# A change to a kernel

A Trainium2 kernel in raw Bass. Each change is traced through the code before it is run; then its result is given, and at the end why.

## The inputs

From the reference program:

~~~python
kernel_name = 'mk_macaron_d1_jaxref_r8_a5b7fc'
~~~

The reference program's inputs, by name, type and shape:

~~~text
L0_attn_x: float32 [1, 1024, 256]
L0_attn_Wq: float32 [256, 256]
L0_attn_Wk: float32 [256, 256]
L0_attn_Wv: float32 [256, 256]
L0_attn_Wo: float32 [256, 256]
L0_attn_norm_w: float32 [256]
L0_ffn_gate_w: float32 [16, 256]
L0_ffn_sgate_w: float32 [1, 256]
L0_ffn_w13: float32 [16, 352, 256]
L0_ffn_w2: float32 [16, 256, 176]
L0_ffn_shared_gate_up_w: float32 [1408, 256]
L0_ffn_shared_down_w: float32 [256, 704]
~~~

## The kernel

This version passes the check below. Parts that the changes do not touch are left out, as marked.

~~~python
from contextlib import ExitStack
import numpy as np
import concourse.bass as bass
from concourse import mybir
F32 = mybir.dt.float32
F32R = mybir.dt.float32r
I32 = mybir.dt.int32
ALU = mybir.AluOpType
ACT = mybir.ActivationFunctionType
AX = mybir.AxisListType
P = 128
N = 1024
D = 256
KD = D // P
HALF = 512
NE, TOPK = 16, 4
FE, FS = 176, 704
GRP = 16
NJ = -(-(NE * FE + FS) // P)
LAST = P // 2
assert NE * FE + FS == (NJ - 1) * P + LAST
NG = NJ * P // GRP
WC = 2 * KD * P + D
NC = NE + 1
NT = N // P
CH = 64
NH = 2
LN_EPS, RMS_EPS = 1e-5, 1e-6
UNITS = 2 * NJ
TURN = 8
NM = UNITS // TURN
LAG = 7
# ... lines 33 to 40 stand in the diff
    shape[axis] = n
    return a.broadcast_to(shape)
def macaron(nc, xT, wffn, wgate, wkqv, woT, normw, consts, out):
    ctx = ExitStack()
    def sb(name, shape, dt=F32):
        return ctx.enter_context(nc.sbuf_tensor(name, shape, dt))
    def sem(name):
        return ctx.enter_context(nc.semaphore(name))
    with ctx:
        ps = ctx.enter_context(nc.psum_tensor("ps", [P, 8, HALF], F32))
        coef_dram = nc.dram_tensor("coef_groups", [NG, N], F32, kind="Internal").ap()
        cst = sb("cst", [P, C_ALL])
        X = sb("X", [P, KD, N])
        XN = sb("XN", [P, KD, N])
        XH = sb("XH", [P, KD, N], F32R)
        XL = sb("XL", [P, KD, N], F32R)
        WR = sb("WR", [P, NJ, WC])
        WH = [sb(f"WH{p}", [P, WC], F32R) for p in range(2)]
        WL = [sb(f"WL{p}", [P, WC], F32R) for p in range(2)]
        WG = sb("WG", [P, KD, NC])
        WA = sb("WA", [P, KD, 3 * D])
        WO = sb("WO", [P, NH, D])
        nw = sb("nw", [P, NH])
        eps_ln = sb("eps_ln", [P, 1])
        eps_rms = sb("eps_rms", [P, 1])
        one = sb("one", [P, 1])
        zeros = sb("zeros", [P, HALF], mybir.dt.bfloat16)
        mean_of = sb("mean_of", [P, P])
        ar = sb("ar", [P, 15 * HALF])
        def area(at, n):
            return ar[:, at:at + n]
        Dv = sb("Dv", [P, NQ, KD, QUART])
        Sq = [area(q * HALF, HALF).rearrange("p (k n) -> p k n", k=KD) for q in range(NQ)]
        Lv = [area(4 * HALF + q * QUART, QUART) for q in range(NQ)]
        Rs = [area(6 * HALF + q * QUART, QUART) for q in range(NQ)]
        STAT_BANK = (4, 6, 5, 7)
        CB = [area(2 * p * HALF, N) for p in range(2)]
        Sg = [area((4 + h) * HALF, HALF) for h in range(2)]
        Hu = [area((6 + i) * HALF, HALF) for i in range(TURN)]
        Hf = [Dv[:, h, :, :].rearrange("p k n -> p (k n)") for h in range(2)]
        HH = [sb(f"HH{h}", [P, HALF], F32R) for h in range(2)]
        HL = [sb(f"HL{h}", [P, HALF], F32R) for h in range(2)]
        lg = sb("lg", [P, NT, NE])
        pe_ = sb("pe_", [P, NT, NE])
        pr = sb("pr", [P, NT, NE])
        m8 = sb("m8", [P, NT, 8])
        t1 = sb("t1", [P, NT])
        t2 = sb("t2", [P, NT])
        sgt = sb("sgt", [P, NT])
        gt = sb("gt", [P, NT, NE])
# ... lines 91 to 120 stand in the diff
        s_cb = [sem(f"s_cb{p}") for p in range(2)]
        s_set = sem("s_set")
        s_mean, s_d, s_sq, s_var, s_ln, s_rs, s_xn, s_xh, s_xl, s_xr = (
            sem(n) for n in "s_mean s_d s_sq s_var s_ln s_rs s_xn s_xh s_xl s_xr".split())
        s_lg, s_lgc, s_ex, s_sgx, s_coef, s_ct, s_cts, s_chain = (
# ... lines 126 to 134 stand in the diff
            if isinstance(v, int) and v <= 0:
                return
            eng.wait_ge(s, v)
        def half(h):
            return slice(h * HALF, (h + 1) * HALF)
        def quarter(q):
            return slice(q * QUART, (q + 1) * QUART)
        def static(x, value=None):
            return isinstance(x, int) and value in (None, x)
        W2 = slice(2 * KD * P, WC)
        def w1(j):
            return slice(0, KD * P) if static(j, NJ - 1) else slice(0, 2 * KD * P)
        def is_last(u):
            return static(u) and u >= UNITS - 2
        def rows(u):
            return slice(P - LAST, P) if is_last(u) else slice(0, P)
        def split_buffers(u, h):
            if static(u) and u >= UNITS - 4:
                return [a[:, u % 2, half(u // 2 % 2)] for a in (XH, XL)]
            return [a[h][:, :] for a in (HH, HL)]
        def kv_bank(c):
            return (ps[:, 2, NH * P:2 * NH * P] if c == 0 else ps[:, 7, 0:NH * P]).rearrange("p (h n) -> p h n", h=NH)
        def turns(eng, body, last):
            body(0)
            with eng.Fori(1, last) as m:
                body(m)
            body(last)
        def ffn_turn(f, m, k, split_h, split_w1, split_w2):
            if k % 2 == 0 and not (static(m, NM - 1) and k == TURN - 2) and not (static(m, 0) and k == 0):
                split_w1(f, TURN // 2 * m + k // 2 + 1, (k // 2 + 1) % 2)
            if not static(m, 0) or k >= SPLIT:
                split_h(TURN * m + k - SPLIT, k % 2)
            if k % 2 == 1 and (not static(m, 0) or k >= SPLIT - 1):
# ... lines 168 to 176 left out
        def _(sp):
            def load_w(j, p):
                sp.dma_start(WR[:, bass.ds(j, 1), :], wffn[bass.ds(j, 1), :, :].rearrange("a p n -> p a n")).then_inc(s_wr[p], 16)
            def load_cb(j, p):
                src = coef_dram[bass.ds(j * (P // GRP), P // GRP), :]
                sp.dma_start(CB[p], spread(src, 1, GRP)).then_inc(s_cb[p], 16)
            for q in range(NQ):
                sp.dma_start(X[:, :, quarter(q)], xT[:, :, quarter(q)]).then_inc(s_xin[q], 16)
            sp.dma_start(WG[:, :, :], wgate).then_inc(s_wg, 16)
            for j in range(RUN):
# ... lines 187 to 189 left out
                if j == 1:
                    sp.dma_start(cst[:, :], consts).then_inc(s_cst, 16)
# ... lines 192 to 194 left out
            for f in range(2):
                sp.wait_ge(s_cts, f + 1)
                er = NE * (FE // GRP)
                rows = coef_dram[0:er, :].rearrange("(e r) n -> e r n", r=FE // GRP)
                sp.dma_start(rows, spread(cT[0:NE, :], 1, FE // GRP)).then_inc(s_cg, 16)
                sp.dma_start(coef_dram[er:NG, :].rearrange("(a r) n -> a r n", a=1),
                             spread(cT[NE:NC, :], 1, NG - er)).then_inc(s_cg, 16)
# ... lines 202 to 220 left out
            for q in range(NQ):
                sp.wait_ge(s_xr, 2 * NQ + q + 1)
                sp.dma_start(out[:, :, quarter(q)], X[:, :, quarter(q)]).then_inc(s_out, 16)
            sp.wait_ge(s_out, 16 * NQ)
        @block.tensor
        def _(pe):
            def keep_warm(n, bank):
                for _ in range(n):
                    pe.matmul(ps[:, bank, :], zeros[:, 0:P], zeros[:, :], start=True, stop=True)
            def stat(q, of_squares):
                for k in range(KD):
                    x = Sq[q][:, k, :] if of_squares else X[:, k, quarter(q)]
                    mm = pe.matmul(ps[:, STAT_BANK[q], 0:QUART], mean_of[:, :], x, start=k == 0, stop=k == KD - 1)
                mm.then_inc(s_var if of_squares else s_mean, 1)
            def mean(c, q):
                if c == 0:
                    pe.wait_ge(s_xin[q], 16)
                else:
                    pe.wait_ge(s_xr, NQ * (c - 1) + q + 1)
                stat(q, False)
            def var(c, q):
                pe.wait_ge(s_sq, NQ * c + q + 1)
# ... lines 243 to 254 left out
            def logit(f, t):
                if t == 0 and f == 0:
                    pe.wait_ge(s_wg, 16)
                pe.wait_ge(s_xn, 2 * NQ * f + t * P // QUART + 1)
                for k in range(KD):
                    mm = pe.matmul(ps[:, 0, t * NC:(t + 1) * NC], XN[:, k, t * P:(t + 1) * P], WG[:, k, :],
                                   start=k == 0, stop=k == KD - 1)
                if t == NT - 1:
                    mm.then_inc(s_lg, 1)
            def turn_coefs(f):
# ... lines 265 to 267 left out
                for t in range(NT):
                    mm = pe.transpose(ps[0:NC, 1 + t // 4, (t % 4) * P:(t % 4 + 1) * P], cf[:, t, :], ident)
                mm.then_inc(s_ct, 1)
            def clear(f):
                pe.wait_ge(s_cts, f + 1)
                for bank in range(4):
                    pe.matmul(ps[:, bank, :], zeros[:, 0:P], zeros[:, :], start=True, stop=False, skip_group_check=True)
            def first(f, u, j, p, h):
                if static(u) and u < 2:
                    pe.wait_ge(s_xl, 2 * f * NQ + 2 * h + 2)
# ... lines 278 to 280 left out
                for what, bank, done, freed in layers[:1] if is_last(u) else layers:
                    wait(pe, freed, UNITS * f + u - 1)
                    n = 0
                    for w, x in ((WH, XH), (WH, XL), (WL, XH)):
                        for k in range(KD):
                            col = (what * KD + k) * P
                            mm = pe.matmul(ps[:, bank + h, :], w[p][:, col:col + P], x[:, k, half(h)],
                                           start=n == 0, stop=n == 5)
                            if n == 5:
                                mm.then_inc(done, 1)
                            n += 1
                            if static(u, 0) and 6 * what + n <= NT:
                                logit(f, 6 * what + n - 1)
            def second(f, u, j, p, h, stop):
# ... lines 295 to 298 left out
                if is_last(u):
                    passes = ((WH, hh, slice(0, P)), (WL, hh, rows(u)))
                else:
                    passes = ((WH, hh, slice(0, P)), (WH, hl, slice(0, P)), (WL, hh, slice(0, P)))
                for n, (w, x, r) in enumerate(passes):
                    for k in range(KD):
                        col = 2 * KD * P + k * P
                        mm = pe.matmul(ps[:, 2 * h + k, :], w[p][r, col:col + P], x[r, :], start=False,
                                       stop=stop and n == len(passes) - 1, skip_group_check=True)
                mm.then_inc(s_l2, 1)
            def ffn(f):
                def late(m, k):
                    second(f, TURN * m + k, TURN // 2 * m + k // 2, k // 2 % 2, k % 2,
                           static(m, NM - 1) and k >= TURN - 2)
                def turn(m):
                    for k in range(TURN):
                        first(f, TURN * m + k, TURN // 2 * m + k // 2, k // 2 % 2, k % 2)
                        if static(m, 0) and k == 2:
                            turn_coefs(f)
                        if static(m, 0) and k == LAG:
                            clear(f)
                        if not static(m, 0) or k >= LAG:
                            late(m, k - LAG)
                turns(pe, turn, NM - 1)
                for k in range(TURN - LAG, TURN):
# ... lines 324 to 370 stand in the diff
                    wait(pe, a_sm, t + 1)
                    wait(pe, a_s1, t + 1)
                    wait(pe, a_ow, t)
                    for h in range(NH):
                        pe.matmul(ps[:, 1, h * P:(h + 1) * P], Va[p][:, h * P:(h + 1) * P], SM[p][:, h * P:(h + 1) * P],
# ... lines 376 to 395 stand in the diff
                        step(2 * m + p, p)
                def product(q):
# ... lines 398 to 404 stand in the diff
                    for d in range(KD):
                        for k in range(NH):
                            mm = pe.matmul(ps[:, Y_BANK[q], d * QUART:(d + 1) * QUART], WO[:, k, d * P:(d + 1) * P],
                                           OT[:, k, quarter(q)], start=k == 0, stop=k == NH - 1)
# ... lines 409 to 416 stand in the diff
                        mm = pe.matmul(ps[:, SS_BANK[q], 0:QUART], mean_of[:, :], Os[q][:, k, :], start=k == 0, stop=k == NH - 1)
                    mm.then_inc(f_ss, 1)
# ... lines 419 to 430 stand in the diff
                outputs(NT - 1, 1)
                rms(2)
                mean(2, 0)
                product(3)
                mean(2, 1)
                rms(3)
            for f in range(2):
                norm_stats(2 * f, 2 * f)
                ffn(f)
                if f == 0:
                    norm_stats(1)
                    attention()
        @block.scalar
        def _(act):
            def norm_scale(c):
                def square(q):
                    act.wait_ge(s_d, NQ * c + q + 1)
                    act.activation(Sq[q], Dv[:, q, :, :], ACT.Square).then_inc(s_sq, 1)
                def scale(q):
                    act.wait_ge(s_var, NQ * c + q + 1)
                    act.activation(Lv[q], ps[:, STAT_BANK[q], 0:QUART], ACT.Ln, bias=eps_ln[:, :]).then_inc(s_ln, 1)
                    act.wait_ge(s_ln, NQ * c + q + 1)
                    act.activation(Rs[q], Lv[q], ACT.Exp, scale=-0.5).then_inc(s_rs, 1)
                def high(q):
                    act.wait_ge(s_xn, NQ * c + q + 1)
                    act.activation(XH[:, :, quarter(q)], XN[:, :, quarter(q)], ACT.Copy).then_inc(s_xh, 1)
                for q in range(2):
                    square(q)
                for q in range(2):
                    scale(q)
# ... lines 461 to 463 left out
                if c == 0:
                    split_w1(0, 0, 0)
                for q in range(2, NQ):
                    scale(q)
                for q in range(2, NQ):
                    high(q)
            def split_w(f, j, p, cols, freed, count, done):
                if f == 0:
                    act.wait_ge(s_wr[p], 16 * (j // 2 + 1) if static(j) else 8 * (j - p) + 16)
                wait(act, freed, count)
                w = WR[:, bass.ds(j, 1), cols].rearrange("p a n -> p (a n)")
                act.activation(WH[p][:, cols], w, ACT.Copy).then_inc(done, 1)
            def split_w1(f, j, p):
                split_w(f, j, p, w1(j), s_u, (UNITS - 2) * f + 2 * j - 2, s_w1h)
            def split_w2(f, j, p):
                split_w(f, j, p, W2, s_l2, UNITS * f + 2 * j - 2, s_w2h)
            def router(f):
                split_w1(f, 1, 1)
                act.wait_ge(s_lgc, f + 1)
                act.activation(pe_[:, :, :], lg[:, :, :], ACT.Exp).then_inc(s_ex, 1)
                sgate = ps[:, 0, 0:NT * NC].rearrange("p (t c) -> p t c", c=NC)[:, :, NE]
                act.activation(sgt[:, :], sgate, ACT.Exp, scale=-1.0).then_inc(s_sgx, 1)
            def ffn(f):
                def silu(u, h):
                    wait(act, s_g, UNITS * f + u + 1)
                    wait(act, s_hu, UNITS * f + u - 1)
                    gate = slice(0, LAST) if is_last(u) else rows(u)
                    act.activation(Sg[h][rows(u), :], ps[gate, 4 + h, :], ACT.Silu).then_inc(s_si, 1)
                def high(u, h):
                    wait(act, s_tc, UNITS * f + u + 1)
                    if static(u) and u >= UNITS - 4:
                        wait(act, s_g, UNITS * (f + 1))
                    else:
                        wait(act, s_l2, UNITS * f + u - 1)
                    act.activation(split_buffers(u, h)[0][rows(u), :], Hf[h][rows(u), :], ACT.Copy).then_inc(s_hh, 1)
                def turn(m):
                    for k in range(TURN):
                        if static(m, NM - 1):
                            ffn_turn(f, m, k, high, split_w1, split_w2)
# ... lines 503 to 509 stand in the diff
                ffn_tail(f, high, split_w2)
            def attention():
                for k in range(KD):
                    if k == 0:
                        act.wait_ge(s_l2, UNITS)
                        act.wait_ge(s_wa, 48)
# ... lines 516 to 565 stand in the diff
                def square(q):
                    act.wait_ge(a_ow, NT // NQ * (q + 1))
                    act.activation(Os[q], OT[:, :, quarter(q)], ACT.Square).then_inc(f_sq, 1)
                def rms(q):
                    act.wait_ge(f_ss, q + 1)
# ... lines 571 to 582 stand in the diff
                square(3)
                for q in range(1, NQ):
                    rms(q)
            act.preload_act_table_set("natural_log_exp_and_others")
            act.wait_ge(s_set, 1)
            norm_scale(0)
            router(0)
            ffn(0)
            act.preload_act_table_set("natural_log_exp_and_others")
            attention()
            norm_scale(2)
            router(1)
            ffn(1)
        @block.gpsimd
        def _(pool):
            def ffn(f):
                def weigh(m, k):
# ... lines 600 to 604 left out
                    pool.tensor_tensor(Hf[h], Hu[k], CB[p][:, half(h)], ALU.mult).then_inc(s_tc, 1)
                def turn(m):
                    for k in range(TURN):
                        weigh(m, k)
                turn(0)
                with pool.Fori(1, NM) as m:
                    turn(m)
            def attention():
# ... lines 613 to 623 stand in the diff
                turn(0)
                with pool.Fori(1, NT // 2) as m:
                    turn(m)
            ffn(0)
            attention()
            ffn(1)
        @block.vector
        def _(dve):
            chain = [0]
            def link(ins):
                chain[0] += 1
                ins.then_inc(s_chain, 1)
                dve.wait_ge(s_chain, chain[0])
            def over_k(a):
                return spread(a, 1, KD)
            def centre(c, q):
                dve.wait_ge(s_mean, NQ * c + q + 1)
                dve.tensor_tensor(Dv[:, q, :, :], X[:, :, quarter(q)], over_k(ps[:, STAT_BANK[q], 0:QUART]),
                                  ALU.subtract).then_inc(s_d, 1)
            def norm(c, begun=0):
                def scale(q):
                    dve.wait_ge(s_rs, NQ * c + q + 1)
                    dve.wait_ge(s_d, NQ * c + q + 1)
                    dve.tensor_tensor(XN[:, :, quarter(q)], Dv[:, q, :, :], over_k(Rs[q]), ALU.mult).then_inc(s_xn, 1)
                def low(q):
                    dve.wait_ge(s_xh, NQ * c + q + 1)
                    dve.tensor_tensor(XL[:, :, quarter(q)], XN[:, :, quarter(q)], XH[:, :, quarter(q)].bitcast(F32),
                                      ALU.subtract).then_inc(s_xl, 1)
                for q in range(begun, 2):
                    centre(c, q)
                scale(0)
                centre(c, 2)
                scale(1)
# ... lines 657 to 665 left out
            def split_w(f, j, p, cols, high, done):
                wait(dve, high, NJ * f + j + 1)
                w = WR[:, bass.ds(j, 1), cols].rearrange("p a n -> p (a n)")
                dve.tensor_tensor(WL[p][:, cols], w, WH[p][:, cols].bitcast(F32), ALU.subtract).then_inc(done, 1)
            def split_w1(f, j, p):
                split_w(f, j, p, w1(j), s_w1h, s_w1l)
# ... lines 672 to 675 left out
            def hidden(f, m, k):
# ... lines 677 to 682 left out
                dve.tensor_tensor(Hu[k][rows(u), :], ps[rows(u), up, :], Sg[h][rows(u), :], ALU.mult).then_inc(s_hu, 1)
            def router(f):
# ... lines 685 to 699 left out
                dve.tensor_reduce(t1[:, :], gt[:, :, :], AX.X, ALU.add)
                link(dve.tensor_copy(cs[0][:, :, NE:2 * NE], eq[:, :, :]))
                a = 0
                for shift in (1, 2, 4, 8):
                    link(dve.tensor_tensor(cs[1 - a][:, :, NE:2 * NE], cs[a][:, :, NE:2 * NE],
                                           cs[a][:, :, NE - shift:2 * NE - shift], ALU.add))
                    a = 1 - a
                hidden(f, 0, 0)
                link(dve.tensor_tensor(lg[:, :, :], cs[a][:, :, NE:2 * NE], experts(t1[:, :]), ALU.add))
                link(dve.scalar_tensor_tensor(pe_[:, :, :], lg[:, :, :], float(TOPK), eq[:, :, :], ALU.is_le, ALU.mult))
                link(dve.tensor_tensor(gt[:, :, :], gt[:, :, :], pe_[:, :, :], ALU.add))
                dve.tensor_tensor(cf[:, :, 0:NE], pr[:, :, :], gt[:, :, :], ALU.mult)
                dve.wait_ge(s_sgx, f + 1)
                link(dve.tensor_scalar(t2[:, :], sgt[:, :], 1.0, None, ALU.add))
                dve.reciprocal(cf[:, :, NE], t2[:, :]).then_inc(s_coef, 1)
            def ffn(f):
                def low(u, h):
                    wait(dve, s_hh, UNITS * f + u + 1)
                    hh, hl = split_buffers(u, h)
                    to = hh[0:LAST, :] if is_last(u) else hl
                    dve.tensor_tensor(to, Hf[h][rows(u), :], hh[rows(u), :].bitcast(F32), ALU.subtract).then_inc(s_hl, 1)
                def turn(m):
                    for k in range(TURN):
                        if static(m, NM - 1):
                            ffn_turn(f, m, k, low, split_w1, split_w2)
                        if not static(m, 0) or k > 0:
                            hidden(f, m, k)
                        if not static(m, NM - 1):
                            ffn_turn(f, m, k, low, split_w1, split_w2)
                turns(dve, turn, NM - 1)
                ffn_tail(f, low, split_w2)
                for q in range(NQ):
                    h = q // 2
                    dve.wait_ge(s_l2, UNITS * (f + 1) - 1 + h)
                    dve.scalar_tensor_tensor(X[:, :, quarter(q)], ps[:, 2 * h:2 * h + 2, q % 2 * QUART:(q % 2 + 1) * QUART], 0.5,
# ... lines 735 to 772 stand in the diff
                            ins = dve.tensor_scalar(to[:, h, :], Su[:, h, :], DC[p][:, h, c:c + 1], None, ALU.mult)
                        ins.then_inc((a_s1, a_st)[c], 1)
# ... lines 775 to 795 stand in the diff
                    y = ps[:, Y_BANK[q], :].rearrange("p (k n) -> p k n", k=KD)
                    dve.tensor_tensor(Yr[q], y, over_k(Or[q]), ALU.mult).then_inc(f_t, 1)
                    dve.wait_ge(f_t, q + 1)
                    dve.tensor_tensor(X[:, :, quarter(q)], X[:, :, quarter(q)], Yr[q], ALU.add).then_inc(s_xr, 1)
                    if q >= 2:
                        centre(2, q - 2)
            dve.memset(mean_of[:, :], 1.0 / D)
            dve.memset(zeros[:, :], 0.0)
            dve.memset(eps_ln[:, :], LN_EPS)
            dve.memset(eps_rms[:, :], RMS_EPS)
            dve.memset(one[:, :], 1.0).then_inc(s_set, 1)
            for a in range(2):
                dve.memset(cs[a][:, :, 0:NE], 0.0)
                dve.memset(SM[a][:, :], 0.0)
            link(dve.memset(ST[0][:, :, :], 0.0))
# ... lines 811 to 817 left out
def layout(inputs):
    a = {k: np.asarray(v) for k, v in inputs.items()}
    def tiles(w):
        return np.ascontiguousarray(w.reshape(-1, P, w.shape[1]).transpose(1, 0, 2))
    w13, w2 = a["L0_ffn_w13"], a["L0_ffn_w2"]
    sgu, sd = a["L0_ffn_shared_gate_up_w"], a["L0_ffn_shared_down_w"]
    pad = np.zeros((NJ * P - NE * FE - FS, D), w13.dtype)
    gate = np.concatenate([w13[:, :FE].reshape(-1, D), sgu[:FS], pad])
    up = np.concatenate([w13[:, FE:].reshape(-1, D), sgu[FS:], pad])
    down = np.concatenate([w2.transpose(0, 2, 1).reshape(-1, D), sd.T, pad])
    w = np.empty((NJ, P, WC), w13.dtype)
    gate[-P + LAST:] = up[-P:-P + LAST]
    down[-P + LAST:] = down[-P:-P + LAST]
    for i, m in enumerate((gate, up)):
        part = m.reshape(NJ, P, KD, P).transpose(0, 3, 2, 1)
        w[:, :, i * KD * P:(i + 1) * KD * P] = part.reshape(NJ, P, KD * P)
    w[:, :, 2 * KD * P:] = down.reshape(NJ, P, D)
    s, t = np.arange(P)[:, None], np.arange(P)[None, :]
    same = s // CH == t // CH
    tri = (same & (s <= t)).astype(np.float32)
    c = np.zeros((P, C_ALL), np.float32)
# ... lines 839 to 845 stand in the diff
        "wgate": tiles(np.concatenate([a["L0_ffn_gate_w"], a["L0_ffn_sgate_w"]]).T),
        "wkqv": tiles(np.concatenate([a["L0_attn_Wk"], a["L0_attn_Wq"], a["L0_attn_Wv"]]).T),
        "woT": tiles(a["L0_attn_Wo"].T),
        "normw": np.ascontiguousarray(a["L0_attn_norm_w"].reshape(NH, P).T),
        "consts": c,
    }
def kernel(**inputs):
    import concourse.bacc as bacc
# ... lines 854 to 857 left out
    out = nc.dram_tensor("out_t", (P, KD, N), F32, kind="ExternalOutput").ap()
# ... lines 859 to 861 left out
    return np.ascontiguousarray(y.transpose(2, 1, 0).reshape(1, N, D))
~~~

## The check

Each version is built for the chip and then run in the instruction-level simulator with its race detector on. The run must end, and the outputs must be finite and agree with the reference within bounds. A version can fail by a data race, a semaphore race, a deadlock, NaN or inf, wrong values, a read of memory that it has not written, or a refusal by the build. The simulator fills memory that was never written with NaN and refuses most reads of bytes that still belong to an earlier tile.

## Change 1, to the kernel above

~~~diff
--- before.py
+++ after.py
@@ -33,8 +33,8 @@
 SPLIT = LAG - 1
 RUN = 8
 NQ, QUART = 4, N // 4
-C_ID, C_TRI, C_CHUNK = 0, 128, 384
-C_ALL = 386
+C_ID, C_TRI = 0, 128
+C_ALL = 384
 def spread(a, axis, n):
     a = a.unsqueeze(axis)
     shape = list(a.shape)
@@ -91,30 +91,31 @@
         eq = sb("eq", [P, NT, NE])
         cs = [sb(f"cs{i}", [P, NT, 2 * NE]) for i in range(2)]
         cf = sb("cf", [P, NT, NC])
-        cT = sb("cT", [NC, N])
-        GQ = area(0, 8 * HALF).rearrange("p (t n) -> p t n", t=NT)
-        VV = area(8 * HALF, 4 * HALF).rearrange("p (t n) -> p t n", t=NT)
-        E1 = [area(12 * HALF + p * D, D) for p in range(2)]
-        E2 = [area(13 * HALF + p * D, D) for p in range(2)]
-        Su = area(14 * HALF, D).rearrange("p (h n) -> p h n", h=NH)
-        Ga = sb("Ga", [P, D])
-        Ka = [sb(f"Ka{p}", [P, D]) for p in range(2)]
-        QKT = [Dv[:, p, :, :].rearrange("p k (i n) -> p (k i) n", n=P) for p in range(2)]
-        Va = [Dv[:, 2, p, :] for p in range(2)]
-        La = [Dv[:, 3, p, :] for p in range(2)]
+        scratch = sb("scratch", [P, N])
+        cT = scratch[0:NC, :]
+        A = area(0, 2 * N).rearrange("p (h n) -> p h n", h=NH)
+        K = area(2 * N, 2 * N).rearrange("p (h n) -> p h n", h=NH)
+        Q = area(4 * N, 2 * N).rearrange("p (h n) -> p h n", h=NH)
+        E1 = XN
+        V = Dv.rearrange("p q k n -> p (q k) n")
+        ones = scratch[:, 0:QUART]
+        Kg = [area(12 * HALF + p * D, D).rearrange("p (h n) -> p h n", h=NH) for p in range(2)]
+        Qd = [area(13 * HALF + p * D, D).rearrange("p (h n) -> p h n", h=NH) for p in range(2)]
+        Kt = [area(14 * HALF + p * D, D) for p in range(2)]
+        Va = [sb(f"Va{p}", [P, D]) for p in range(2)]
+        Su = sb("Su", [P, NH, P])
         DC = [sb(f"DC{p}", [P, NH, 2]) for p in range(2)]
         SM = [sb(f"SM{p}", [P, NH * P]) for p in range(2)]
         ST = [sb(f"ST{i}", [P, NH, P]) for i in range(4)]
         OT = XN
-        Os = [area(q * HALF, HALF).rearrange("p (k n) -> p k n", k=NH) for q in range(NQ)]
-        Ol = [area(8 * HALF + q * QUART, QUART) for q in range(NQ)]
-        Or = [area(10 * HALF + q * QUART, QUART) for q in range(NQ)]
-        Yr = [area((4 + q) * HALF, HALF).rearrange("p (k n) -> p k n", k=KD) for q in range(2)] + [Dv[:, q, :, :] for q in (2, 3)]
+        Os = [a.rearrange("p (k n) -> p k n", k=NH) for a in
+              (scratch[:, HALF:2 * HALF], scratch[:, 0:HALF], area(0, HALF), area(HALF, HALF))]
+        Ol = [area(10 * HALF + q * QUART, QUART) for q in range(NQ)]
+        Or = [area(2 * HALF + q * QUART, QUART) for q in range(NQ)]
+        Yr = [area(at * HALF, HALF).rearrange("p (k n) -> p k n", k=KD) for at in (4, 5, 8, 9)]
         SS_BANK, Y_BANK = (6, 0, 7, 1), (4, 5, 3, 2)
         ident = cst[:, C_ID:C_ID + P]
-        tri = cst[:, C_TRI:C_TRI + P]
         tri2 = cst[:, C_TRI:C_TRI + NH * P].bitcast(I32)
-        chunk = cst[:, C_CHUNK:C_CHUNK + 2]
         s_xin = [sem(f"s_xin{q}") for q in range(NQ)]
         s_cst, s_wg, s_wa, s_out, s_cg = (sem(n) for n in ("s_cst", "s_wg", "s_wa", "s_out", "s_cg"))
         s_wr = [sem(f"s_wr{p}") for p in range(2)]
@@ -126,9 +127,10 @@
             sem(n) for n in "s_lg s_lgc s_ex s_sgx s_coef s_ct s_cts s_chain".split())
         s_w1h, s_w1l, s_w2h, s_w2l, s_g, s_u, s_si, s_hu, s_tc, s_hh, s_hl, s_l2 = (
             sem(n) for n in "s_w1h s_w1l s_w2h s_w2l s_g s_u s_si s_hu s_tc s_hh s_hl s_l2".split())
-        a_wh, a_wl, a_kq, a_z, a_sg, a_v, a_q, a_g, a_L, a_ex, a_b, a_e, a_dc, a_k, a_qk, a_va, a_c, a_qkT, a_kv, a_sm, \
-            a_su, a_s1, a_st, a_o, a_ow, a_wo = (sem("a_" + n) for n in (
-                "wh wl kq z sg v q g L ex b e dc k qk va c qkT kv sm su s1 st o ow wo").split())
+        a_wh, a_wl, a_kp, a_qp, a_sk, a_sq, a_q, a_wo = (sem("a_" + n) for n in "wh wl kp qp sk sq q wo".split())
+        a_ones, a_g, a_L, a_f, a_A, a_e = (sem("a_" + n) for n in "ones g L f A e".split())
+        a_vp, a_v, a_va, a_qk, a_c, a_kt, a_dc, a_sc, a_kv, a_sm, a_su, a_s1, a_st, a_o, a_ow = (
+            sem("a_" + n) for n in "vp v va qk c kt dc sc kv sm su s1 st o ow".split())
         f_sq, f_ss, f_ln, f_r, f_y, f_t = (sem("f_" + n) for n in "sq ss ln r y t".split())
         block = ctx.enter_context(nc.Block())
         def wait(eng, s, v):
@@ -324,47 +326,51 @@
                     late(NM - 1, k)
             def attention():
                 pe.wait_ge(a_wl, KD)
+                def project(h, e, cols, bank, done):
+                    n = 0
+                    for w, x in ((WH, XH), (WH, XL), (WL, XH)):
+                        for k in range(KD):
+                            mm = pe.matmul(ps[:, bank + 2 * h + e, :], w[k][:, cols + e * P:cols + (e + 1) * P], x[:, k, half(h)],
+                                           start=n == 0, stop=n == 5)
+                            n += 1
+                    mm.then_inc(done, 1)
+                for cols, bank, done in ((0, 0, a_kp), (D, 4, a_qp)):
+                    for h in range(2):
+                        pe.wait_ge(s_xl, NQ + 2 * h + 2)
+                        for e in range(NH):
+                            project(h, e, cols, bank, done)
                 for t in range(NT):
-                    p, q = t % 2, t * P // QUART
-                    tile = slice(t * P, (t + 1) * P)
-                    pe.wait_ge(s_xl, NQ + q + 1)
-                    for bank, cols, done, freed in ((0, slice(0, 2 * D), a_kq, a_q), (2, slice(2 * D, 3 * D), a_z, a_v)):
-                        wait(pe, freed, t - 1)
-                        n = 0
-                        for x, w in ((XH, WH), (XL, WH), (XH, WL)):
-                            for k in range(KD):
-                                mm = pe.matmul(ps[:, bank + p, 0:cols.stop - cols.start], x[:, k, tile], w[k][:, cols],
-                                               start=n == 0, stop=n == 5)
-                                n += 1
-                        mm.then_inc(done, 1)
-                keep_warm(12, 4)
-                pe.wait_ge(a_q, NT)
+                    if t == 0:
+                        pe.wait_ge(a_sk, 4)
+                    wait(pe, a_v, t - 3)
+                    n = 0
+                    for x, w in ((XH, WH), (XL, WH), (XH, WL)):
+                        for k in range(KD):
+                            mm = pe.matmul(ps[:, t % 4, 0:D], x[:, k, t * P:(t + 1) * P], w[k][:, 2 * D:3 * D],
+                                           start=n == 0, stop=n == 5)
+                            n += 1
+                    mm.then_inc(a_vp, 1)
+                pe.wait_ge(a_q, 4)
+                keep_warm(24, 4)
                 pe.wait_ge(a_v, NT)
-                def sums(t, p):
-                    wait(pe, a_L, t + 1)
-                    wait(pe, a_dc, t)
-                    pe.matmul(ps[:, 6, 0:D], tri, La[p], start=True, stop=True)
+                def turn_k(t, p):
+                    wait(pe, a_qk, t + 1)
+                    wait(pe, a_kt, t)
                     for h in range(NH):
-                        mm = pe.matmul(ps[:, 0, 2 * h:2 * h + 2], La[p][:, h * P:(h + 1) * P], chunk, start=True, stop=True)
-                    mm.then_inc(a_b, 1)
-                def turn_qk(t, p):
-                    wait(pe, a_qk, t + 1)
-                    wait(pe, a_qkT, t)
-                    for i, src in enumerate((E1, E2)):
-                        for h in range(NH):
-                            mm = pe.transpose(ps[:, 3, (2 * i + h) * P:(2 * i + h + 1) * P], src[p][:, h * P:(h + 1) * P], ident)
+                        mm = pe.transpose(ps[:, 3, h * P:(h + 1) * P], Kg[p][:, h, :], ident)
                     mm.then_inc(a_c, 1)
                 def scores(t, p):
-                    wait(pe, a_qkT, t + 1)
-                    wait(pe, a_st, t)
+                    wait(pe, a_st, t - 1)
                     for h in range(NH):
-                        pe.matmul(ps[:, 2, h * P:(h + 1) * P], QKT[p][:, 2 + h, :], QKT[p][:, h, :], start=True, stop=True)
+                        mm = pe.matmul(ps[:, 2, h * P:(h + 1) * P], Kg[p][:, h, :], Qd[p][:, h, :], start=True, stop=True)
+                    mm.then_inc(a_sc, 1)
                 def kv(t, p):
+                    wait(pe, a_kt, t + 1)
                     wait(pe, a_va, t + 1)
                     for h in range(NH):
                         for c in range(2):
                             r = slice(c * CH, (c + 1) * CH)
-                            mm = pe.matmul(kv_bank(c)[:, h, :], E2[p][r, h * P:(h + 1) * P],
+                            mm = pe.matmul(kv_bank(c)[:, h, :], Kt[p][r, h * P:(h + 1) * P],
                                            Va[p][r, h * P:(h + 1) * P], start=True, stop=True)
                     mm.then_inc(a_kv, 1)
                 def outputs(t, p):
@@ -376,20 +382,14 @@
                                   start=True, stop=False, skip_group_check=True)
                         for c in range(2):
                             mm = pe.matmul(ps[:, 1, h * P + c * CH:h * P + (c + 1) * CH], ST[2 * p + c][:, h, :],
-                                           QKT[p][:, h, c * CH:(c + 1) * CH], start=False, stop=c == 1, skip_group_check=True)
+                                           Qd[p][:, h, c * CH:(c + 1) * CH], start=False, stop=c == 1, skip_group_check=True)
                     mm.then_inc(a_o, 1)
                 def step(t, p):
-                    sums(t, p)
-                    if static(t, 0):
-                        keep_warm(8, 4)
-                    if not static(t, 0):
-                        turn_qk(t - 1, 1 - p)
-                    if static(t, 1):
-                        keep_warm(0, 4)
+                    turn_k(t, p)
                     if not static(t, 0) and not static(t, 1):
                         outputs(t - 2, p)
+                    scores(t, p)
                     if not static(t, 0):
-                        scores(t - 1, 1 - p)
                         kv(t - 1, 1 - p)
                 def turn(m):
                     for p in range(2):
@@ -398,7 +398,7 @@
                     if q == 0:
                         pe.wait_ge(a_wo, 1)
                     if q == 2:
-                        pe.wait_ge(a_qkT, NT)
+                        pe.wait_ge(a_kt, NT)
                     if q == 3:
                         pe.wait_ge(a_st, NT)
                     pe.wait_ge(a_ow, NT // NQ * (q + 1))
@@ -409,8 +409,6 @@
                     mm.then_inc(f_y, 1)
                 def rms(q):
                     pe.wait_ge(f_sq, q + 1)
-                    if q == 0:
-                        pe.wait_ge(a_dc, NT)
                     if q == 2:
                         pe.wait_ge(a_st, NT)
                     for k in range(NH):
@@ -419,12 +417,10 @@
                 turn(0)
                 with pe.Fori(1, NT // 2) as m:
                     turn(m)
-                turn_qk(NT - 1, 1)
+                outputs(NT - 2, 0)
                 product(0)
-                outputs(NT - 2, 0)
+                kv(NT - 1, 1)
                 product(1)
-                scores(NT - 1, 1)
-                kv(NT - 1, 1)
                 rms(0)
                 rms(1)
                 product(2)
@@ -503,7 +499,7 @@
                         silu(TURN * m + k, k % 2)
                         if static(m, 0) and k == 2:
                             act.wait_ge(s_ct, f + 1)
-                            act.activation(cT[:, :], ps[0:NC, 1:3, :], ACT.Copy).then_inc(s_cts, 1)
+                            act.activation(cT, ps[0:NC, 1:3, :], ACT.Copy).then_inc(s_cts, 1)
                         if not static(m, NM - 1):
                             ffn_turn(f, m, k, high, split_w1, split_w2)
                 turns(act, turn, NM - 1)
@@ -516,50 +512,58 @@
                     act.activation(WH[k][:, :], WA[:, k, :], ACT.Copy).then_inc(a_wh, 1)
                 norm_scale(1)
                 act.preload_act_table(ACT.Sigmoid)
-                for t in range(NT):
-                    act.wait_ge(a_kq, t + 1)
-                    act.activation(GQ[:, t, :], ps[:, t % 2, :], ACT.Sigmoid).then_inc(a_sg, 1)
-                    act.wait_ge(a_z, t + 1)
-                    act.activation(VV[:, t, :], ps[:, 2 + t % 2, 0:D], ACT.Copy).then_inc(a_v, 1)
+                for to, bank, done, out_done in ((A, 0, a_kp, a_sk), (Q, 4, a_qp, a_sq)):
+                    for h in range(2):
+                        for e in range(NH):
+                            act.wait_ge(done, 2 * h + e + 1)
+                            act.activation(to[:, e, half(h)], ps[:, bank + 2 * h + e, :], ACT.Sigmoid).then_inc(out_done, 1)
                 act.preload_act_table_set("natural_log_exp_and_others")
+                def values(t):
+                    act.wait_ge(a_vp, t + 1)
+                    act.activation(V[:, t, :], ps[:, t % 4, 0:D], ACT.Copy).then_inc(a_v, 1)
+                def logs(q):
+                    g = A[:, :, quarter(q)]
+                    act.wait_ge(a_sk, 4)
+                    act.activation(g, g, ACT.Exp, scale=-1.0).then_inc(a_g, 1)
+                    act.wait_ge(a_g, q + 1)
+                    act.activation(g, g, ACT.Ln, bias=one[:, :]).then_inc(a_L, 1)
+                    act.wait_ge(a_L, q + 1)
+                    act.activation(K[:, :, quarter(q)], g, ACT.Exp, scale=-1.0).then_inc(a_f, 1)
+                def decays(q):
+                    act.wait_ge(a_A, q + 1)
+                    a = A[:, :, quarter(q)]
+                    act.activation(E1[:, :, quarter(q)], a, ACT.Exp, scale=-1.0)
+                    act.activation(a, a, ACT.Exp).then_inc(a_e, 1)
+                logs(0)
+                logs(1)
+                for t in range(4):
+                    values(t)
+                for q in range(NQ):
+                    decays(q)
+                    if q < 2:
+                        logs(q + 2)
+                        values(2 * q + 4)
+                        values(2 * q + 5)
                 split_w1(1, 0, 0)
-                def logs(t, p):
-                    g = GQ[:, bass.ds(t, 1), 0:D].rearrange("p a n -> p (a n)")
-                    if static(t, 0):
-                        act.wait_ge(a_sg, NT)
-                    act.activation(Ga[:, :], g, ACT.Exp, scale=-1.0).then_inc(a_g, 1)
-                    wait(act, a_g, t + 1)
-                    wait(act, a_b, t - 1)
-                    act.activation(La[p], Ga[:, :], ACT.Ln, bias=one[:, :]).then_inc(a_L, 1)
-                    wait(act, a_L, t + 1)
-                    wait(act, a_qk, t - 1)
-                    act.activation(Ka[p][:, :], La[p], ACT.Exp, scale=-1.0).then_inc(a_ex, 1)
-                def decays(t, p):
-                    wait(act, a_b, t + 1)
-                    wait(act, a_c, t - 1)
-                    wait(act, a_kv, t - 1)
-                    act.activation(E2[p], ps[:, 6, 0:D], ACT.Exp)
-                    act.activation(E1[p], ps[:, 6, 0:D], ACT.Exp, scale=-1.0).then_inc(a_e, 1)
-                    wait(act, a_st, t - 1)
-                    act.activation(DC[p][:, :, :], ps[:, 0, 0:4].rearrange("p (h c) -> p h c", h=NH), ACT.Exp,
-                                   scale=-1.0).then_inc(a_dc, 1)
                 def turned(t, p):
                     wait(act, a_c, t + 1)
-                    wait(act, a_o, t - 1)
-                    act.activation(QKT[p], ps[:, 3, :].rearrange("p (i n) -> p i n", i=4), ACT.Copy).then_inc(a_qkT, 1)
+                    wait(act, a_kv, t - 1)
+                    act.activation(Kt[p], ps[:, 3, 0:D], ACT.Copy).then_inc(a_kt, 1)
+                def chunk_decays(t, p):
+                    wait(act, a_st, t - 1)
+                    ends = E1[:, :, bass.ts(t, P)].rearrange("p h (c n) -> p h c n", n=CH)[:, :, :, CH - 1]
+                    act.activation(DC[p][:, :, :], ends, ACT.Copy).then_inc(a_dc, 1)
                 def outputs(t):
                     wait(act, a_o, t + 1)
                     o = ps[:, 1, 0:NH * P].rearrange("p (h n) -> p h n", h=NH)
                     act.activation(OT[:, :, bass.ts(t, P)], o, ACT.Copy).then_inc(a_ow, 1)
                 def step(t, p):
-                    if not static(t, 0):
-                        turned(t - 1, 1 - p)
-                    if not static(t, NT):
-                        decays(t, p)
+                    if static(t, 0):
+                        act.wait_ge(a_e, NQ)
+                    turned(t, p)
+                    chunk_decays(t, p)
                     if not static(t, 0) and not static(t, 1):
                         outputs(t - 2)
-                    if not static(t, NT) and not static(t, NT - 1):
-                        logs(t + 1, 1 - p)
                 def turn(m):
                     for p in range(2):
                         step(2 * m + p, p)
@@ -571,12 +575,11 @@
                     act.activation(Ol[q], ps[:, SS_BANK[q], 0:QUART], ACT.Ln, bias=eps_rms[:, :]).then_inc(f_ln, 1)
                     act.wait_ge(f_ln, q + 1)
                     act.activation(Or[q], Ol[q], ACT.Exp, scale=-0.5).then_inc(f_r, 1)
-                logs(0, 0)
                 turns(act, turn, NT // 2 - 1)
                 square(0)
-                turned(NT - 1, 1)
                 outputs(NT - 2)
                 square(1)
+                act.wait_ge(a_qk, NT)
                 square(2)
                 rms(0)
                 outputs(NT - 1)
@@ -613,11 +616,14 @@
                 for k in range(KD):
                     pool.wait_ge(a_wh, k + 1)
                     pool.tensor_tensor(WL[k][:, :], WA[:, k, :], WH[k][:, :].bitcast(F32), ALU.subtract).then_inc(a_wl, 1)
+                pool.memset(ones, 1.0).then_inc(a_ones, 1)
+                pool.wait_ge(a_ones, 1)
+                pool.memset(ones.rearrange("p (c n) -> p c n", n=CH)[:, :, 0], 0.0).then_inc(a_ones, 1)
                 def stage(t, p):
                     if static(t, 0):
                         pool.wait_ge(a_v, NT)
                     wait(pool, a_o, t - 1)
-                    pool.tensor_copy(Va[p], VV[:, bass.ds(t, 1), :].rearrange("p a n -> p (a n)")).then_inc(a_va, 1)
+                    pool.tensor_copy(Va[p][:, :], V[:, bass.ds(t, 1), :].rearrange("p a n -> p (a n)")).then_inc(a_va, 1)
                 def turn(m):
                     for p in range(2):
                         stage(2 * m + p, p)
@@ -735,38 +741,42 @@
                                              X[:, :, quarter(q)], ALU.mult, ALU.add).then_inc(s_xr, 1)
             def attention():
                 norm(1)
-                for t in range(NT):
-                    dve.wait_ge(a_sg, t + 1)
-                    dve.tensor_tensor(GQ[:, t, D:2 * D], ps[:, t % 2, D:2 * D], GQ[:, t, D:2 * D], ALU.mult).then_inc(a_q, 1)
+                for i in range(4):
+                    h, e = i // 2, i % 2
+                    dve.wait_ge(a_sq, i + 1)
+                    dve.tensor_tensor(Q[:, e, half(h)], ps[:, 4 + i, :], Q[:, e, half(h)], ALU.mult).then_inc(a_q, 1)
                 for k in range(NH):
                     ins = dve.tensor_scalar(WO[:, k, :], WO[:, k, :], nw[:, k:k + 1], None, ALU.mult)
                 ins.then_inc(a_wo, 1)
-                split_w1(1, 0, 0)
-                def keys(t, p):
-                    wait(dve, a_ex, t + 1)
-                    dve.tensor_scalar(Ka[p][:, :], Ka[p][:, :], -1.0, 1.0, ALU.mult, ALU.add).then_inc(a_k, 1)
+                dve.wait_ge(a_ones, 2)
+                for q in range(NQ):
+                    dve.wait_ge(a_f, q + 1)
+                    f = K[:, :, quarter(q)]
+                    dve.tensor_scalar(f, f, -1.0, 1.0, ALU.mult, ALU.add)
+                    for h in range(NH):
+                        a = A[:, h, quarter(q)]
+                        ins = dve.tensor_tensor_scan(a, ones, a, 0.0, ALU.mult, ALU.add)
+                    ins.then_inc(a_A, 1)
+                dve.wait_ge(a_A, NQ)
+                dve.wait_ge(a_q, 4)
                 def decayed(t, p):
-                    if static(t, 0):
-                        dve.wait_ge(a_q, NT)
-                    wait(dve, a_k, t + 1)
-                    wait(dve, a_e, t + 1)
-                    q = GQ[:, bass.ds(t, 1), D:2 * D].rearrange("p a n -> p (a n)")
-                    dve.tensor_tensor(E1[p], q, E1[p], ALU.mult)
-                    dve.tensor_tensor(E2[p], Ka[p][:, :], E2[p], ALU.mult).then_inc(a_qk, 1)
-                def states(t, p, between=None):
+                    dve.wait_ge(a_e, 1 if static(t, 0) else NQ)
+                    wait(dve, a_o, t - 1)
+                    dve.tensor_tensor(Qd[p], Q[:, :, bass.ts(t, P)], E1[:, :, bass.ts(t, P)], ALU.mult)
+                    dve.tensor_tensor(Kg[p], K[:, :, bass.ts(t, P)], A[:, :, bass.ts(t, P)], ALU.mult).then_inc(a_qk, 1)
+                def masked(t, p):
+                    dve.copy_predicated(SM[p][:, :], tri2, ps[:, 2, 0:NH * P]).then_inc(a_sm, 1)
+                def states(t, p, between):
                     wait(dve, a_st, t)
-                    wait(dve, a_o, t - 1)
                     wait(dve, a_kv, t + 1)
                     for c in range(2):
-                        dve.tensor_tensor(Su, ST[2 * p + c][:, :, :], kv_bank(c), ALU.add).then_inc(a_su, 1)
-                        if c == 0:
-                            dve.copy_predicated(SM[p][:, :], tri2, ps[:, 2, 0:NH * P]).then_inc(a_sm, 1)
-                        elif between:
-                            between()
+                        dve.tensor_tensor(Su[:, :, :], ST[2 * p + c][:, :, :], kv_bank(c), ALU.add).then_inc(a_su, 1)
+                        if between[c]:
+                            between[c]()
                         wait(dve, a_su, 2 * t + c + 1)
                         if c == 0:
                             wait(dve, a_dc, t + 1)
-                        if c == 1:
+                        else:
                             wait(dve, a_o, t)
                         to = ST[(2 * p + c + 1) % 4]
                         for h in range(NH):
@@ -775,21 +785,24 @@
                         if c == 0:
                             wait(dve, a_s1, t + 1)
                 def step(t, p):
+                    def scores():
+                        masked(t, p)
                     def following():
-                        if not static(t, NT) and not static(t, NT - 1):
-                            keys(t + 1, 1 - p)
-                    if not static(t, NT):
-                        decayed(t, p)
+                        decayed(t + 1, 1 - p)
                     if static(t, 0):
                         following()
+                        dve.wait_ge(a_sc, 1)
+                        scores()
                     else:
-                        states(t - 1, 1 - p, following)
+                        states(t - 1, 1 - p, (None if static(t, NT) else scores,
+                                              None if static(t, NT) or static(t, NT - 1) else following))
                 def turn(m):
                     for p in range(2):
                         step(2 * m + p, p)
-                keys(0, 0)
+                decayed(0, 0)
                 turns(dve, turn, NT // 2 - 1)
                 step(NT, 0)
+                split_w1(1, 0, 0)
                 for q in range(NQ):
                     dve.wait_ge(f_y, q + 1)
                     dve.wait_ge(f_r, q + 1)
@@ -839,7 +852,6 @@
     c[:, C_ID:C_ID + P] = np.eye(P)
     c[:, C_TRI:C_TRI + P] = tri
     c[:, C_TRI + P:C_TRI + 2 * P] = tri
-    c[:, C_CHUNK:C_CHUNK + 2] = s // CH == np.arange(2)[None, :]
     return {
         "xT": tiles(a["L0_attn_x"][0].T),
         "wffn": w,
~~~

### Trace

1. Hunks in order.
- Constants: `C_CHUNK` goes and `C_ALL` is 384.
- Buffers: `Ga`, `Ka`, `GQ` and `QKT` go. `scratch`, `A`, `K`, `Q`, `E1 = XN`, `V` on `Dv`, `Kg`/`Qd`/`Kt` in `ar`, and `Va`, `Su` are new; `Os`, `Ol`, `Or`, `Yr` move.
- Semaphores: a new a_ set, with `a_kp`, `a_sk`, `a_A`, `a_sc` and `a_kt` among the new names.
- TensorE: K and Q projected feature-major into banks 0-3 and 4-7, V into banks 0-3. `turn_k` uses bank 3, `scores` bank 2, `kv` banks 2 and 7; `step` and the tail are reordered.
- ScalarE: sigmoids, `logs`, `decays`, `values`, `turned`, `chunk_decays`.
- GpSimd: `ones` is set, and `Va` is staged from `V`.
- VectorE: scan, `decayed`, `masked`, `states`, and a later `split_w1(1, 0, 0)`.
- Layout: the chunk columns are dropped.

2. Space. Removed per partition: `Ga` 1 KiB, `Ka` 2 KiB, `cT` 4 KiB. Added: `scratch` 4 KiB, `Va` 2 KiB, `Su` 1 KiB. The two are equal, and `cst` shrinks by 8 bytes. `Kt` ends at 14*512 + 512 = 7680, which is the size of `ar`.

3. Do `A`, `K` and `Q` overwrite live norm data? `A` covers columns 0-2047, the place of `Sq`. The K projection's first wait is `s_xl >= NQ + 2`, yet TensorE has already issued `norm_stats(1)`, so its reads of `Sq` precede. The Trainium skill's TensorE page says matmuls start and complete in program order. `K` covers 2048-4095, over `Lv` and `Rs`, and is written after `a_sk >= 4`; those sigmoids follow `s_xl >= NQ + 4`. Nothing live is lost here.

4. Projection banks. The Q projections into banks 4-7 follow the K ones, the last of which waits `s_xl >= NQ + 4`, so reads of the statistics banks are over. `values(t)` frees bank t % 4, and `wait(pe, a_v, t - 3)` at t = 4 asks for `a_v >= 1`, the read of tile 0. `pe.wait_ge(a_sk, 4)` frees the K banks before V.

5. The scan. `ones` is 1.0 with zeros at columns 0, 64, 128 and 192, ordered by `a_ones`, and VectorE waits for 2. The state therefore restarts at each chunk of 64. The result b gives `E1 = exp(-b)` and `A = exp(b)`, and `ends` takes column 63 of each chunk, which is the chunk's decay. The values agree in meaning with the old triangle product.

6. `E1` and `OT` share `XN`. `OT` tile t-2 is written after `a_o >= t - 1`, and that output used `Qd`, made from `E1` of the same tile. `chunk_decays` of that tile raises `a_dc`, which VectorE's `states` waits for before it raises `a_s1`, and TensorE's `outputs` waits for `a_s1` before it raises `a_o`; and tile t-2 differs from tile t. That sharing is ordered.

7. TensorE steps by hand. `step(t, p)` issues `turn_k(t)`, then `outputs(t - 2)` for t >= 2, then `scores(t)`, then `kv(t - 1)` for t >= 1. `turn_k` begins with `wait(pe, a_qk, t + 1)`, and `a_qk` rises once per `decayed`.
- t = 0: needs `a_qk >= 1`, from `decayed(0)`.
- t = 1: needs `a_qk >= 2` and `a_kt >= 1`; then `scores(1)` and `kv(0)`.
- t = 2: needs `a_qk >= 3`, and only afterwards issues `outputs(0)`.

8. VectorE steps by hand. `decayed(0, 0)` runs before the turns, and its `a_o` wait at -1 is skipped by `v <= 0`. `step(0)` calls `following()`, which is `decayed(1)`; its `wait(dve, a_o, 0)` is skipped, so `a_qk` = 2. Then it waits for `a_sc >= 1` and does `masked(0)`. `step(1)` calls `states(0, 0, (scores, following))`. After `a_kv >= 1`, c = 0 does `Su`, `masked(1)`, and the scaling that raises `a_s1` to 1. Then c = 1 does `Su` and calls `following()`, which is `decayed(2)`.

9. What does `decayed(2)` wait for? `wait(dve, a_o, t - 1)` with t = 2 is `a_o >= 1`. The only increment of `a_o` is `mm.then_inc(a_o, 1)` in TensorE's `outputs`, and the first is `outputs(0)`. That call stands in `step(2)` behind `turn_k(2)`, which waits for `a_qk >= 3`. The third `a_qk` increment is on the last instruction of `decayed(2)` itself. VectorE waits for TensorE's `outputs(0)`, and TensorE waits in front of it for VectorE's `decayed(2)`.

10. Could anything break that circle? The TensorE queue may pull weight loads ahead, but the skill keeps matmuls in program order, and a semaphore wait in front of `turn_k(2)` holds the later instructions. No other engine increments `a_qk` or `a_o`. The old code had no `a_o` wait in `decayed`; it stood in `states`. Other engines only stall: ScalarE's `turned(2)` needs `a_c >= 3` from `turn_k(2)`, and GpSimd's third stage needs `a_o >= 1`. The cycle holds on every schedule.

11. Bank 2 at the start. `scores(1)` has only `wait(pe, a_st, t - 1)`, value 0, hence skipped. Does something else order `masked(0)`, which reads bank 2, before it? `turn_k(1)` waits for `a_qk >= 2`, which is raised before `masked(0)` on VectorE, and `a_kt >= 1` comes from ScalarE. So `scores(1)` may write bank 2 while `masked(0)` reads it. From t = 2 on, `a_st >= t - 1` covers `masked(t - 1)`. This is a real unordered pair in the first turn, though its overlap depends on timing.

12. The tail. `kv(NT - 1, 1)` waits only for `a_kt >= 8` and `a_va >= 8`, and `outputs(6)` before it gives `a_s1 >= 7`. The c = 1 read of bank 7 in `states(6)` comes after that increment, so it is unordered too. The removed `scores(NT - 1, 1)` used to carry the wait `a_st >= 7`. The run would not get so far.

13. Weighing. The circle between `decayed(2)` and `turn_k(2)` stops every run in the third attention tile. The missing order on bank 2 in step 11 comes slightly earlier in the program and could be reported as a race instead. The certain fault is ranked first: the forecast is that the run will not end, with a data race as second choice.

Verdict before the run: it deadlocks (chance of passing: 3 in 100).

### Result

The version failed with a data race.

~~~text
PsumBankConflict: PSUM bank conflict (core 0): PE WRITE(ps) and the earlier DVE READ(ps) both use PSUM bank 2, partitions 0-31, and nothing orders them: the earlier instruction is DVE instruction #256 and engine PE is only synchronized with DVE instructions through #255.
Prior Instruction I-3503 : DVE CopyPredicated wait:S[a_sc]>=1 out=[dt.float32@SM0_set:[[256, 128], [1, 256]]] in=[dt.int32@cst_set+128:[[384, 128], [1, 256]], dt.float32@ps_set+1024:[[4096, 128], [1, 256]]]  update:S[a_sm]++1
Current Instruction I-1089 :  PE Matmult out=[dt.float32@ps_set+1024:[[4096, 128], [1, 128]]] in=[dt.float32@ar_set+6912:[[7680, 128], [1, 128]], dt.float32@ar_set+6400:[[7680, 128], [1, 128]]] start_tensor_calc=True stop_tensor_calc=True tile_size=(128, 128) tile_position=(0, 0) 
Prior Instruction Traceback:
  File
~~~

## Trying a fix

Step 11 found it: DVE #256, `CopyPredicated` behind `a_sc`>=1, is `masked(0)`; the PE `Matmult` at `ps`+1024, reading `ar`+6912 and +6400, is `scores(1)`, h = 0. It must wait for `a_sm`. The faults of steps 9 and 12 are repaired too.

~~~diff
--- before.py
+++ after.py
@@ -361,9 +361,10 @@
                     mm.then_inc(a_c, 1)
                 def scores(t, p):
-                    wait(pe, a_st, t - 1)
+                    wait(pe, a_sm, t)
                     for h in range(NH):
                         mm = pe.matmul(ps[:, 2, h * P:(h + 1) * P], Kg[p][:, h, :], Qd[p][:, h, :], start=True, stop=True)
                     mm.then_inc(a_sc, 1)
                 def kv(t, p):
+                    wait(pe, a_st, t)
                     wait(pe, a_kt, t + 1)
                     wait(pe, a_va, t + 1)
@@ -386,7 +387,7 @@
                     mm.then_inc(a_o, 1)
                 def step(t, p):
-                    turn_k(t, p)
                     if not static(t, 0) and not static(t, 1):
                         outputs(t - 2, p)
+                    turn_k(t, p)
                     scores(t, p)
                     if not static(t, 0):
~~~

`a_sm` >= t orders `masked(t - 1)` and the c = 0 read before it ahead of `scores(t)`. `a_st` >= t in `kv` covers bank 7, the tail included. `outputs(t - 2)` now precedes `turn_k(t)`; its `a_sm` and `a_s1` counts are raised before `decayed(t)` waits, so the circle opens. Counts by hand reach tile 7 without a new one. No space is added. Unseen risk lies in the moved buffers after the third tile. Chance of passing: 85 in 100.

The patched version passed the check.

The run confirms that the three repairs, printed in two hunks, together pass. None was tried alone, so the deadlock and the tail race stay arguments on paper, and the patched version was not run on a chip. The patch cures the fault: `scores(1)` now really waits for the mask copy. It makes `turn_k(t)` queue behind the waits of `outputs(t - 2)`, but gives up no part of the change. The printed lines show no further place to mend.

## Why change 1 failed

Two engines that use one PSUM bank and quadrant need an order between them; the message states this rule. Before the change, `wait(pe, a_st, t)` in `scores` held it until `states(t - 1)`, with its `copy_predicated`, was done.

The second rule concerns the circle: a wait must not stand in front of work that its own count depends on. In the original kernel VectorE's `a_o` waits stood in `states`, behind `decayed`, so `a_qk` could rise first.

A chip is exposed too: the Trainium skill's PSUM page says a TensorE write and a VectorE read overlapping there raise `PSUM_COLLISION` and give wrong data. Whether these overlap is not run.

The trace in hindsight. Step 13 went wrong. Step 11 named the right pair, then called its overlap dependent on timing, and step 13 ranked the circle first. The unordered access needs no real overlap to be reported. No wait separates the pair on any schedule, and `scores(1)` stands in `step(1)`, ahead of `turn_k(2)`, so it is met before the queue can stall.

The circle of steps 7 to 10 holds in the printed code, but no run showed it. The patched version lacks it, because `outputs(t - 2)` now stands ahead of `turn_k(t)`. Step 12's unordered tail `kv(NT - 1, 1)` also holds on paper, not run; the patched version closes it with `wait(pe, a_st, t)` in `kv`. Step 11 overlooked that `kv(0)` writes bank 2 as well, with the same missing order against `masked(0)`; in the patched version it follows `scores(1)` and its new wait.

To carry over. When a change lowers a wait's value on a PSUM bank, compute it for the first trips, where the helper drops values of 0, and find what else orders the bank's last reader. Rank a pair that no wait orders by where its second access stands in the program, ahead of a later deadlock.
